# A change to a kernel

A Trainium2 kernel in raw Bass. Each change is traced through the code before it is run; then its result is given, and at the end why.

## The inputs

From the reference program:

~~~python
kernel_name = 'mk_xattn_ffn_d1_seqx_r8_f024b9'
~~~

The reference program's inputs, by name, type and shape:

~~~text
x: float32 [8, 256, 256]
ctx_512: float32 [8, 64, 64]
L0_xattn_Wq: float32 [256, 256]
L0_xattn_Wkv_expand: float32 [512, 64]
L0_xattn_Wout: float32 [256, 256]
L0_ffn_w1: float32 [1024, 256]
L0_ffn_g1: float32 [256]
L0_ffn_w2: float32 [1024, 256]
L0_ffn_g2: float32 [256]
L0_ffn_w3: float32 [256, 1024]
L0_ffn_g3: float32 [1024]
~~~

## The kernel

This version passes the check below. Parts that the changes do not touch are left out, as marked.

~~~python
import concourse.bass as bass
from concourse import mybir
from contextlib import ExitStack
fp32 = mybir.dt.float32
bf16 = mybir.dt.bfloat16
i16 = mybir.dt.int16
ALU = mybir.AluOpType
ACT = mybir.ActivationFunctionType
AX = mybir.AxisListType
P = 128
ROUND = 1.5 * 2.0 ** 23
INT_BIAS = 0x4080
MASKED = -3.0e38
def need(engine, semaphore, value):
    if isinstance(value, int) and value <= 0:
        return
    engine.wait_ge(semaphore, value)
def build_program(nc, x_d, ctx_d, wq_d, wkv_d, wout_d, w1_d, g1_d, w2_d, g2_d, w3_d, g3_d, out_d):
    B, S, D = x_d.shape
    SK, L = ctx_d.shape[1:]
    H = w1_d.shape[0]
    NH = 16
    HD = D // NH
    TB = S // P
    DC = D // P
    HC = H // P
    HPC = NH // DC
    PR = HPC // 2
    BD = TB * D
    NT = B * TB
    WN = H * D // P
    BLK = WN // P
    stack = ExitStack()
    with stack:
        def sb(name, shape, dt=fp32):
            return stack.enter_context(nc.sbuf_tensor(name, shape, dt))
        def bank(name, columns=512):
            return stack.enter_context(nc.psum_tensor(name, [P, columns], fp32))
        def sem(name):
            return stack.enter_context(nc.semaphore(name))
        x_sb = sb("x_sb", [P, NT * D])
        wq_in = sb("wq_in", [P, DC, D])
        wout_in = sb("wout_in", [P, DC, D])
# ... lines 44 to 46 left out
        g12 = sb("g12", [P, 2, D])
# ... lines 48 to 55 left out
        woutT = sb("woutT", [P, DC, D])
# ... lines 57 to 91 left out
        bank4, bank5, bank6, bank7 = bank("bank4"), bank("bank5"), bank("bank6"), bank("bank7")
        halves = (bank6, bank7)
        down_banks = (bank4, bank7)
        x0_in, x_in, wq_ld, ctx_ld, wkv_ld, wout_ld, w_ld, g_ld = map(sem, (
            "x0_in", "x_in", "wq_ld", "ctx_ld", "wkv_ld", "wout_ld", "w_ld", "g_ld"))
        ones_set, const_set, ident_set, cast_set = map(sem, (
            "ones_set", "const_set", "ident_set", "cast_set"))
        wqT_done, ctxT_done, wkvT_done, kT_done, v_done, woutT_done = map(sem, (
            "wqT_done", "ctxT_done", "wkvT_done", "kT_done", "v_done", "woutT_done"))
        wqT_set, ctxT_set, wkvT_set, kT_set, v_set, woutT_set = map(sem, (
            "wqT_set", "ctxT_set", "wkvT_set", "kT_set", "v_set", "woutT_set"))
# ... lines 103 to 106 left out
        scores_done, max_ready, shifted, probs_ready, sums_ready, recip_ready = map(sem, (
            "scores_done", "max_ready", "shifted", "probs_ready", "sums_ready", "recip_ready"))
# ... lines 109 to 114 left out
        tanh_ready, tern_ready, wT_done, wT_ready = map(sem, (
            "tanh_ready", "tern_ready", "wT_done", "wT_ready"))
        def live(b):
            return not isinstance(b, int) or b < B
        xc = sb("xc", [P, TB, D])
        u = sb("u", [P, TB, 2, D])
        u_max = sb("u_max", [P, TB, 2])
        fb_bn = sb("fb_bn", [P, TB, 6])
        fb_mv = sb("fb_mv", [P, TB, 2])
# ... lines 124 to 129 left out
        qs_x = sb("qs_x", [P, TB, 2])
        dq_x = sb("dq_x", [P, B * TB * 2])
        d2_x = sb("d2_x", [P, B * TB * 2])
        round_c = sb("round_c", [P, 2])
        q_x = sb("q_x", [P, TB, 2, D])
# ... lines 135 to 139 left out
        c_h = sb("c_h", [P, 2, H])
# ... lines 141 to 146 left out
        qs_h = sb("qs_h", [P, 2])
        dq_h = sb("dq_h", [P, 2])
        q_h = sb("q_h", [P, 2, H])
        hT = sb("hT", [P, 2, HC, P], bf16)
        y = sb("y", [P, 2, D])
        b_bn, b_stats, xc_ready, u_ready, b_ve, b_a, u_max_ready = map(sem, (
            "b_bn", "b_stats", "xc_ready", "u_ready", "b_ve", "b_a", "u_max_ready"))
        um_scaled, mx_ready, rmx_ready, qsx_ready, dqx_ready, d2x_ready = map(sem, (
            "um_scaled", "mx_ready", "rmx_ready", "qsx_ready", "dqx_ready", "d2x_ready"))
        qx_ready, xT_done, xqT_ready = map(sem, ("qx_ready", "xT_done", "xqT_ready"))
        up1_done, up2_done, gate_ready, hh_ready, sq_ready, c_ready, cm_ready = map(sem, (
            "up1_done", "up2_done", "gate_ready", "hh_ready", "sq_ready", "c_ready", "cm_ready"))
        ms_ready, r_ready, ah_ready, mh_ready, rmh_ready, qsh_ready, dqh_ready = map(sem, (
            "ms_ready", "r_ready", "ah_ready", "mh_ready", "rmh_ready", "qsh_ready", "dqh_ready"))
        qh_ready, hT_done, hT_ready, down_done, y_ready = map(sem, (
            "qh_ready", "hT_done", "hT_ready", "down_done", "y_ready"))
        stored = (sem("stored_even"), sem("stored_odd"))
        def low_half(ap):
            return ap.bitcast(bf16).rearrange("p (n two) -> p n two", two=2)[:, :, 0]
        def schedule(engine, slot):
            for T in range(1, 2 * TB):
                slot(T, T % TB, T // TB)
            with engine.Fori(2, B - 2) as j:
                for t in range(TB):
                    slot(TB * j + t, t, j)
            for T in range(NT - 2 * TB, NT + 2):
                slot(T, T % TB, T // TB)
        def live_tile(T):
            return not isinstance(T, int) or 0 <= T < NT
        def tile_cols(b, t, n=D):
            return bass.ds(b * BD + t * D, n)
        with nc.Block() as block:
            @block.sync
            def _(sp):
                def load_x(b0, n):
                    return sp.dma_start(
                        x_sb[:, b0 * BD:(b0 + n) * BD].rearrange("p (n d) -> p n d", d=D),
                        x_d[b0:b0 + n].rearrange("b (t p) d -> p (b t) d", p=P))
# ... lines 185 to 196 left out
                def store(T, t):
                    need(sp, y_ready, T + 1)
                    sp.dma_start(out_d.rearrange("b s d -> (b s) d")[bass.ds(T * P, P), :],
                                 y[:, t, :]).then_inc(stored[t], 16)
# ... lines 201 to 206 left out
            def _(pool):
# ... lines 208 to 262 left out
                keys(0)
                pool.wait_ge(v_set, 1)
                values(0)
                norm(1)
                keys(1)
                norm(2)
                pool.wait_ge(v_set, 4)
                def iteration(j):
                    if live(j + 3):
                        norm(j + 3)
                    if live(j + 2):
                        keys(j + 2)
                    if live(j + 1):
                        values(j + 1)
                def factor(b):
                    need(pool, b_stats, b + 1)
                    g.tensor_tensor(out=fb_ve[:], in0=fb_mv[:, :, 1], in1=one_eps[:], op=ALU.mult).then_inc(b_ve, 1)
                    need(pool, b_ve, 2 * b + 1)
                    g.tensor_tensor(out=fb_ve[:], in0=fb_ve[:], in1=eps_eps[:], op=ALU.add).then_inc(b_ve, 1)
                    need(pool, b_ve, 2 * b + 2)
                    g.tensor_tensor(out=fb_a[:], in0=fb_ve[:], in1=neg_half[:], op=ALU.pow).then_inc(b_a, 1)
                def scaled(b):
                    need(pool, xc_ready, b + 1)
                    need(pool, qx_ready, 2 * b)
                    for t in range(TB):
                        last = g.tensor_tensor(out=u[:, t, :, :],
                                               in0=xc[:, t, :].unsqueeze(1).to_broadcast([P, 2, D]),
                                               in1=g12[:], op=ALU.mult)
                    last.then_inc(u_ready, 1)
                def root(T, t):
                    need(pool, ms_ready, T + 1)
                    g.tensor_tensor(out=r_h[:, t:t + 1], in0=ms_h[:, t:t + 1], in1=neg_half[:, 0:1],
                                    op=ALU.pow).then_inc(r_ready, 1)
                    need(pool, r_ready, T + 1)
                    g.tensor_tensor(out=a_h[:, t:t + 1], in0=r_h[:, t:t + 1], in1=dq_x[:, bass.ds(2 * T + 1, 1)],
                                    op=ALU.mult).then_inc(ah_ready, 1)
                def gained(T, t):
                    need(pool, hh_ready, T + 1)
                    g.tensor_tensor(out=c_h[:, t, :], in0=hh[:, t, :], in1=g3b[:], op=ALU.mult).then_inc(c_ready, 1)
                def slot(T, t, b):
                    if live_tile(T):
                        gained(T, t)
                        root(T, t)
                    if t == 1 and live(b + 2):
                        factor(b + 2)
                        scaled(b + 2)
                iteration(0)
                with pool.Fori(1, 4) as j:
                    iteration(j)
                iteration(4)
                iteration(5)
                pool.wait_ge(g_ld, 48)
                factor(0)
                scaled(0)
                iteration(6)
                factor(1)
                scaled(1)
                slot(0, 0, 0)
                schedule(pool, slot)
            @block.tensor
            def _(pe):
                def transpose(out, in_, n=P):
                    return nc.tensor.matmul(out, in_, ident[0:n, 0:n], is_transpose=True, start=True, stop=True)
                pe.wait_ge(ident_set, 1)
                def square_T(bank_, w):
                    for kc in range(DC):
                        for oc in range(DC):
                            last = transpose(bank_[:, (kc * DC + oc) * P:(kc * DC + oc + 1) * P],
                                             w[:, oc, kc * P:(kc + 1) * P])
                    return last
                def values_of(b):
                    for n in range(2):
                        last = nc.tensor.matmul((bank4 if b % 4 == 0 else bank7)[:, n * D:(n + 1) * D], ctxT[:, b + n, :, :],
                                                wkvT[:, D:2 * D], start=True, stop=True)
                    last.then_inc(v_done, 1)
                def normT(b):
                    need(pe, n_ready, b + 1)
                    for kc in range(DC):
                        for t in range(TB):
                            last = transpose(bank6[:, kc * S + t * P:kc * S + (t + 1) * P],
                                             nrm[:, t, kc * P:(kc + 1) * P])
                    last.then_inc(nT_done, 1)
# ... lines 345 to 352 left out
                def scores(b):
                    need(pe, shifted, 2 * b)
                    for c in range(DC):
                        nc.tensor.matmul(wide[:, c * 512:(c + 1) * 512], ident_h[:], mask_h[:],
                                         start=True, stop=False)
                    need(pe, qT_ready, b + 1)
                    need(pe, kp_ready, b + 1)
                    for t in range(TB):
                        for c in range(DC):
                            n = t * DC + c
                            last = nc.tensor.matmul(wide[:, n * 512:(n + 1) * 512], qT[:, c, t * P:(t + 1) * P],
                                                    k_diag[:, c, :, :], start=(t == 1), stop=True)
                        last.then_inc(scores_done, 1)
                def probs_T(b, t):
                    need(pe, probs_ready, 2 * b + t + 1)
                    if t == 0 and live(b + 2):
                        need(pe, nT_ready, b + 3)
                    for g in range(2):
                        if t == 1:
                            need(pe, pT_ready, 4 * b + g + 1)
                        for i in range(PR):
                            n = g * PR + i
                            last = transpose(halves[g][:, i * P:(i + 1) * P], probs[:, t, n * P:(n + 1) * P])
                        last.then_inc(pT_done, 1)
                def weigh(b):
                    need(pe, pT_ready, 4 * b + 4)
                    need(pe, vp_ready, b + 1)
                    need(pe, bank4_free, b + 1)
                    for c in range(DC):
                        for r in range(PR):
                            last = nc.tensor.matmul(bank4[32 * r:32 * r + 32, c * S:(c + 1) * S],
                                                    v_pair[:, c * PR + r, :, :], probsT[:, c * PR + r, :],
                                                    start=True, stop=True)
                    last.then_inc(pv_done, 1)
                def recip_T(b):
                    need(pe, recip_wide, b + 1)
                    if live(b + 2):
                        need(pe, qT_ready, b + 3)
                    for c in range(DC):
                        for t in range(TB):
                            last = transpose(bank5[:, c * S + t * P:c * S + (t + 1) * P], recip_w[:, t, c * P:(c + 1) * P])
                    last.then_inc(rT_done, 1)
                def project(b):
                    need(pe, attnT_ready, b + 1)
                    for t in range(TB):
                        for c in range(DC):
                            last = nc.tensor.matmul(bank4[:, t * D:(t + 1) * D], attnT[:, c, t * P:(t + 1) * P],
                                                    woutT[:, c, :], start=(c == 0), stop=(c == DC - 1))
                    last.then_inc(wo_done, 1)
                def weights_T(i):
                    need(pe, tern_ready, i + 1)
                    for n in range(BLK):
                        last = nc.tensor.matmul(wide[:].bitcast(bf16)[:, n * P:(n + 1) * P],
                                                w_tern[:, n * P:(n + 1) * P], ident_h[:],
                                                is_transpose=True, start=True, stop=True)
                    last.then_inc(wT_done, 1)
# ... lines 409 to 435 left out
                pe.wait_ge(v_set, 2)
                values_of(4)
                values_of(6)
                pe.wait_ge(wout_ld, 16)
                square_T(bank6, wout_in).then_inc(woutT_done, 1)
                pe.wait_ge(woutT_set, 1)
                normT(2)
                def iteration(j, i=None):
                    first = isinstance(j, int) and j == 0
                    if live(j + 1):
                        scores(j + 1)
                    if first:
                        pe.wait_ge(v_set, 4)
                    probs_T(j, 0)
                    if not first:
                        project(j - 1)
                    probs_T(j, 1)
                    if live(j + 2):
                        query(j + 2)
                    weigh(j)
                    if i is not None:
                        need(pe, shifted, 2 * j + 4)
                        weights_T(i)
                    recip_T(j)
                    if live(j + 3):
                        normT(j + 3)
                    if i is not None:
                        need(pe, wT_ready, i + 1)
# ... lines 464 to 471 left out
                def transposed(bank_, q, n):
                    return nc.tensor.matmul(bank_[:].bitcast(bf16)[:, n * P:(n + 1) * P], low_half(q), ident_h[:],
                                            is_transpose=True, start=True, stop=True)
                def tokens_T(b):
                    need(pe, xqT_ready, b)
                    for t in range(TB):
                        need(pe, qx_ready, 2 * b + t + 1)
                        for w in range(2):
                            for c in range(DC):
                                last = transposed(bank6, q_x[:, t, w, c * P:(c + 1) * P], (t * 2 + w) * DC + c)
                    last.then_inc(xT_done, 1)
                def up(T, t, b):
                    for w, done in ((0, up1_done), (1, up2_done)):
                        if w == 0:
                            need(pe, xqT_ready, b + 1)
                            need(pe, gate_ready, T)
                        else:
                            need(pe, hh_ready, T)
                        w_cols = wT[:, w * WN:(w + 1) * WN].rearrange("p (n c k) -> p n c k", c=DC, k=P)
                        for n in range(H // 512):
                            for c in range(DC):
                                last = nc.tensor.matmul(wide[:, (w * 2 + n) * 512:(w * 2 + n + 1) * 512],
                                                        xqT[:, t, w, c, :], w_cols[:, 4 * n:4 * n + 4, c, :],
                                                        start=(c == 0), stop=(c == DC - 1))
                        last.then_inc(done, 1)
                def hidden_T(T, t):
                    need(pe, qh_ready, T + 1)
                    for n in range(HC):
                        last = transposed(bank5, q_h[:, t, n * P:(n + 1) * P], n)
                    last.then_inc(hT_done, 1)
                def down(T, t):
                    need(pe, hT_ready, T + 1)
                    need(pe, y_ready, T - 1)
                    w_cols = wT[:, 2 * WN:3 * WN].rearrange("p (o n k) -> p n o k", o=DC, k=P)
                    for n in range(HC):
                        last = nc.tensor.matmul(down_banks[t][:, 0:D], hT[:, t, n, :], w_cols[:, n, :, :],
                                                start=(n == 0), stop=(n == HC - 1))
                    last.then_inc(down_done, 1)
                def slot(T, t, b):
                    if live_tile(T + 1):
                        up(T + 1, 1 - t, b + t)
                    if live_tile(T - 1):
                        hidden_T(T - 1, 1 - t)
                    if t == 0 and live(b + 1):
                        tokens_T(b + 1)
                    if live_tile(T - 1):
                        down(T - 1, 1 - t)
                iteration(6)
                tokens_T(0)
                need(pe, xqT_ready, 1)
                probs_T(7, 0)
                project(6)
                probs_T(7, 1)
                need(pe, shifted, 2 * B)
                up(0, 0, 0)
                weigh(7)
                recip_T(7)
                slot(0, 0, 0)
                project(7)
                need(pe, bank4_free, B + 1)
                schedule(pe, slot)
            @block.scalar
            def _(act):
                a = nc.scalar
                def normalise(b):
                    need(act, nb_done, 2 * b + 2)
                    need(act, nT_done, b)
                    for t in range(TB):
                        last = a.activation(nrm[:, t, :], x_sb[:, tile_cols(b, t)], ACT.Identity,
                                            scale=ln_rstd[:, t:t + 1], bias=ln_nb[:, t:t + 1])
                    last.then_inc(n_ready, 1)
                def norm_T_copy(b):
                    need(act, nT_done, b + 1)
                    a.copy(nT[:].rearrange("p c s -> p (c s)"), bank6[:]).then_inc(nT_ready, 1)
                def query_copy(b):
                    need(act, q_done, b + 1)
                    need(act, scores_done, 2 * b)
                    a.copy(qT[:].rearrange("p c s -> p (c s)"), bank5[:]).then_inc(qT_ready, 1)
                def probs_T_copy(b, t):
                    for g in range(2):
                        need(act, pT_done, 4 * b + 2 * t + g + 1)
                        a.copy(probsT[:, g * PR:(g + 1) * PR, t * P:(t + 1) * P],
                               halves[g][:].rearrange("p (n s) -> p n s", s=P)).then_inc(pT_ready, 1)
                def recip_widen(b):
                    need(act, recip_ready, b + 1)
                    a.copy(recip_w[:].rearrange("p t (n d) -> p (t n) d", d=HD),
                           recip[:].rearrange("p t n -> p (t n)").unsqueeze(2).to_broadcast(
                               [P, TB * NH, HD])).then_inc(recip_wide, 1)
                def recip_T_copy(b):
                    need(act, rT_done, b + 1)
                    a.copy(recipT[:].rearrange("p c s -> p (c s)"), bank5[:]).then_inc(rT_ready, 1)
                def exponentials(b, t):
                    need(act, shifted, 2 * b + t + 1)
                    a.activation(probs[:, t, :], probs[:, t, :], ACT.Exp).then_inc(probs_ready, 1)
                def abs_sums(i):
                    a.activation(wT[:, bass.ds(i * WN, WN)], w_in[:, bass.ds(i * WN, WN)], ACT.Abs,
                                 accum_out=abs_sum[:, bass.ds(i, 1)]).then_inc(abs_done, 1)
                def weight_tanh(i):
                    a.activation(w_tanh[:], w_in[:, bass.ds(i * WN, WN)], ACT.Tanh,
                                 scale=w_inv[:, bass.ds(i, 1)]).then_inc(tanh_ready, 1)
                act.dma_start(wq_in[:], wq_d.rearrange("(n p) l -> p n l", p=P)).then_inc(wq_ld, 16)
                normalise(0)
                norm_T_copy(0)
                query_copy(0)
                act.wait_ge(kT_done, 1)
                a.copy(kT[:, 1, :], wide[:, 1536:2048]).then_inc(kT_set, 1)
                act.wait_ge(x_in, 16)
                normalise(1)
                norm_T_copy(1)
                query_copy(1)
                for n, bank_ in ((4, bank4), (6, bank7)):
                    act.wait_ge(v_done, n // 2 + 1)
                    a.copy(v_all[:, n:n + 2, :].rearrange("p b d -> p (b d)"), bank_[:]).then_inc(v_set, 1)
                exponentials(0, 0)
                act.wait_ge(woutT_done, 1)
                a.copy(woutT[:].rearrange("p c s -> p (c s)"), bank6[:]).then_inc(woutT_set, 1)
                exponentials(0, 1)
                normalise(2)
                def iteration(j, meanwhile=None):
                    if not isinstance(j, int) or j:
                        recip_T_copy(j - 1)
                    if live(j + 2):
                        norm_T_copy(j + 2)
                    if meanwhile is not None:
                        meanwhile()
                    recip_widen(j)
                    probs_T_copy(j, 0)
                    probs_T_copy(j, 1)
                    if live(j + 3):
                        normalise(j + 3)
                    if live(j + 2):
                        query_copy(j + 2)
                    if live(j + 1):
                        exponentials(j + 1, 0)
                        exponentials(j + 1, 1)
                def all_abs_sums():
                    act.wait_ge(w_ld, 48)
                    for i in range(3):
                        abs_sums(i)
                iteration(0, all_abs_sums)
                act.wait_ge(inv_ready, 1)
                with act.Fori(1, 4) as j:
                    iteration(j, lambda: weight_tanh(j - 1))
                iteration(4)
                act.wait_ge(ln_in, 1)
                a.activation(w_ln[:], w_ln[:], ACT.Ln).then_inc(ln_out, 1)
                iteration(5)
                act.wait_ge(const_set, 3)
                def quantise(b):
                    need(act, u_ready, b + 1)
                    need(act, qsx_ready, b + 1)
                    need(act, xT_done, b)
                    for t in range(TB):
                        for w in range(2):
                            last = a.activation(q_x[:, t, w, :], u[:, t, w, :], ACT.Identity,
                                                scale=qs_x[:, t, w:w + 1], bias=round_c[:, 0:1])
                        last.then_inc(qx_ready, 1)
                def tokens_T_copy(b):
                    need(act, xT_done, b + 1)
                    need(act, up2_done, 2 * b)
                    a.activation(xqT[:].rearrange("p t w c k -> p (t w c k)"), bank6[:].bitcast(i16), ACT.Identity,
                                 bias=round_c[:, 1:2]).then_inc(xqT_ready, 1)
                def silu(T, t, b):
                    need(act, up1_done, T + 1)
                    need(act, dqx_ready, b + 1)
                    a.activation(gate[:, t, :], wide[:, 0:H], ACT.Silu,
                                 scale=dq_x[:, bass.ds(2 * T, 1)]).then_inc(gate_ready, 1)
                def square(T, t):
                    need(act, hh_ready, T + 1)
                    a.activation(sq_junk[:], hh[:, t, :], ACT.Square,
                                 accum_out=sum_sq[:, t:t + 1]).then_inc(sq_ready, 1)
                def hidden_T_copy(T, t):
                    need(act, hT_done, T + 1)
                    a.activation(hT[:, t, :, :].rearrange("p n k -> p (n k)"), bank5[:].bitcast(i16), ACT.Identity,
                                 bias=round_c[:, 1:2]).then_inc(hT_ready, 1)
                def slot(T, t, b):
                    if t == 1 and live(b + 1):
                        tokens_T_copy(b + 1)
                    if live_tile(T):
                        square(T, t)
                    if live_tile(T + 1):
                        silu(T + 1, 1 - t, b + t)
                    if t == 0 and live(b + 1):
                        quantise(b + 1)
                    if live_tile(T - 1):
                        hidden_T_copy(T - 1, 1 - t)
                iteration(6, lambda: quantise(0))
                tokens_T_copy(0)
                iteration(7)
                silu(0, 0, 0)
                recip_T_copy(7)
                slot(0, 0, 0)
                schedule(act, slot)
            @block.vector
            def _(dve):
                v = nc.vector
                def measure(b):
                    need(dve, stats_done, b)
                    need(dve, nb_done, 2 * b)
                    for t in range(TB):
                        v.bn_stats(ln_bn[:, t, :], x_sb[:, tile_cols(b, t)]).then_inc(bn_done, 1)
                    need(dve, bn_done, 2 * b + 2)
                def aggregate(b):
                    for t in range(TB):
                        last = v.bn_aggr(ln_mv[:, t, :], ln_bn[:, t, :])
                    last.then_inc(stats_done, 1)
                def by_head(ap, t):
                    return ap[:].rearrange("p (t n k) -> p t n k", t=TB, k=SK)[:, t, :, :]
# ... lines 680 to 689 left out
                def sums(b, between=None):
                    for t in range(TB):
                        if t == 1 and between is not None:
                            between()
                        need(dve, probs_ready, 2 * b + t + 1)
                        v.tensor_reduce(out=row_sum[:, t, :], in_=probs[:, t, :].rearrange("p (n k) -> p n k", k=SK),
                                        op=ALU.add, axis=AX.X).then_inc(sums_ready, 1)
                    need(dve, sums_ready, 2 * b + 2)
                    v.reciprocal(recip[:], row_sum[:]).then_inc(recip_ready, 1)
                def divide(b):
                    need(dve, pv_done, b + 1)
                    need(dve, rT_ready, b + 1)
                    v.tensor_tensor(attnT[:].rearrange("p c s -> p (c s)"), bank4[:],
                                    recipT[:].rearrange("p c s -> p (c s)"), ALU.mult).then_inc(attnT_ready, 1)
                def residual(b):
                    need(dve, wo_done, b + 1)
                    cols = bass.ds(b * BD, BD)
                    v.tensor_tensor(x_sb[:, cols], bank4[:], x_sb[:, cols], ALU.add).then_inc(bank4_free, 1)
                def ternary(i):
                    need(dve, tanh_ready, i + 1)
                    v.tensor_scalar(w_tern[:], w_tanh[:], ROUND, ROUND, ALU.add, ALU.subtract).then_inc(tern_ready, 1)
                def weights_T_copy(i):
                    need(dve, wT_done, i + 1)
                    v.tensor_copy(wT[:, bass.ds(i * WN, WN)], wide[:].bitcast(bf16)[:, 0:WN]).then_inc(wT_ready, 1)
# ... lines 714 to 745 left out
                def iteration(j, i=None, meanwhile=None):
                    first = isinstance(j, int) and j == 0
                    if not first:
                        divide(j - 1)
                    sums(j)
                    if i is not None:
                        ternary(i)
                    if meanwhile is not None:
                        meanwhile()
                    if live(j + 3):
                        measure(j + 3)
                    if live(j + 1):
                        maximum(j + 1, 0)
                    if live(j + 3):
                        aggregate(j + 3)
                    if live(j + 1):
                        maximum(j + 1, 1)
                    if not first:
                        residual(j - 1)
                    if live(j + 1):
                        shift(j + 1, 0)
                        shift(j + 1, 1)
                    if i is not None:
                        weights_T_copy(i)
# ... lines 770 to 772 left out
                def step(instruction):
                    steps[0] += 1
                    instruction.then_inc(ws_step, 1)
                    dve.wait_ge(ws_step, steps[0])
# ... lines 777 to 791 left out
                v.scalar_tensor_tensor(out=w_ln[:], in0=w_s[:], scalar=1.0, in1=one_minus, op0=ALU.add,
                                       op1=ALU.mult).then_inc(ln_in, 1)
                def measure_sum(b):
                    need(dve, b_stats, b)
                    for t in range(TB):
                        v.bn_stats(fb_bn[:, t, :], x_sb[:, tile_cols(b, t)]).then_inc(b_bn, 1)
                    need(dve, b_bn, 2 * b + 2)
                def centre(b):
                    for t in range(TB):
                        last = v.bn_aggr(fb_mv[:, t, :], fb_bn[:, t, :])
                    last.then_inc(b_stats, 1)
                    need(dve, b_stats, b + 1)
                    for t in range(TB):
                        last = v.tensor_scalar(xc[:, t, :], x_sb[:, tile_cols(b, t)], fb_mv[:, t, 0:1], None,
                                               ALU.subtract)
                    last.then_inc(xc_ready, 1)
                def token_max(b):
                    need(dve, u_ready, b + 1)
                    v.tensor_reduce(out=u_max[:], in_=u[:], op=ALU.max, axis=AX.X,
                                    apply_absolute_value=True).then_inc(u_max_ready, 1)
                def scales_1(b):
                    need(dve, b_a, b + 1)
                    need(dve, u_max_ready, b + 1)
                    v.tensor_tensor(m_x[:], u_max[:], fb_a[:].unsqueeze(2).to_broadcast([P, TB, 2]),
                                    ALU.mult).then_inc(um_scaled, 1)
                def scales_2(b):
                    need(dve, um_scaled, b + 1)
                    v.tensor_scalar(m_x[:], m_x[:], 1e-4, None, ALU.max).then_inc(mx_ready, 1)
                def scales_3(b):
                    need(dve, mx_ready, b + 1)
                    v.reciprocal(rm_x[:], m_x[:]).then_inc(rmx_ready, 1)
                    v.tensor_tensor(dq_x[:, bass.ds(b * 2 * TB, 2 * TB)].rearrange("p (t w) -> p t w", w=2), m_x[:],
                                    w_ath[:, 0:2].unsqueeze(1).to_broadcast([P, TB, 2]),
                                    ALU.mult).then_inc(dqx_ready, 1)
                def scales_4(b):
                    cols = bass.ds(b * 2 * TB, 2 * TB)
                    need(dve, rmx_ready, b + 1)
                    v.scalar_tensor_tensor(out=qs_x[:], in0=rm_x[:], scalar=127.0,
                                           in1=fb_a[:].unsqueeze(2).to_broadcast([P, TB, 2]), op0=ALU.mult,
                                           op1=ALU.mult).then_inc(qsx_ready, 1)
                    need(dve, dqx_ready, b + 1)
                    v.scalar_tensor_tensor(out=d2_x[:, cols], in0=dq_x[:, cols], scalar=1.0 / H, in1=dq_x[:, cols],
                                           op0=ALU.mult, op1=ALU.mult).then_inc(d2x_ready, 1)
                def gated(T, t):
                    need(dve, gate_ready, T + 1)
                    need(dve, up2_done, T + 1)
                    v.tensor_tensor(hh[:, t, :], gate[:, t, :], wide[:, H:2 * H], ALU.mult).then_inc(hh_ready, 1)
                def mean_square(T, t):
                    need(dve, sq_ready, T + 1)
                    v.tensor_scalar(ms_h[:, t:t + 1], sum_sq[:, t:t + 1], d2_x[:, bass.ds(2 * T + 1, 1)], 1e-8,
                                    ALU.mult, ALU.add).then_inc(ms_ready, 1)
                def hidden_max(T, t):
                    need(dve, c_ready, T + 1)
                    v.tensor_reduce(out=c_max[:, t:t + 1], in_=c_h[:, t, :], op=ALU.max, axis=AX.X,
                                    apply_absolute_value=True).then_inc(cm_ready, 1)
# ... lines 847 to 851 left out
                def hidden_recip(T, t):
                    one = slice(t, t + 1)
                    need(dve, mh_ready, T + 1)
                    v.reciprocal(rm_h[:, one], m_h[:, one]).then_inc(rmh_ready, 1)
                    v.tensor_scalar(dq_h[:, one], m_h[:, one], w_ath[:, 2:3], None, ALU.mult).then_inc(dqh_ready, 1)
                def hidden_scale(T, t):
                    one = slice(t, t + 1)
                    need(dve, rmh_ready, T + 1)
                    v.tensor_scalar(qs_h[:, one], rm_h[:, one], a_h[:, one], 127.0, ALU.mult, ALU.mult).then_inc(qsh_ready, 1)
                def quantise(T, t):
                    need(dve, qsh_ready, T + 1)
                    need(dve, hT_done, T - 1)
                    v.tensor_scalar(q_h[:, t, :], c_h[:, t, :], qs_h[:, t:t + 1], ROUND + INT_BIAS, ALU.mult,
                                    ALU.add).then_inc(qh_ready, 1)
                def finish(T, t, b):
                    need(dve, down_done, T + 1)
                    need(dve, dqh_ready, T + 1)
                    need(dve, stored[t], 16 * b)
                    v.scalar_tensor_tensor(out=y[:, t, :], in0=down_banks[t][:, 0:D], scalar=dq_h[:, t:t + 1],
                                           in1=x_sb[:, bass.ds(T * D, D)], op0=ALU.mult,
                                           op1=ALU.add).then_inc(y_ready, 1)
                def slot(T, t, b):
                    front = t == 0 and live(b + 1)
                    if live_tile(T):
                        gated(T, t)
                    if live_tile(T - 1):
                        hidden_clip(T - 1, 1 - t)
                    if front:
                        token_max(b + 1)
                    if t == 1 and live(b + 2):
                        measure_sum(b + 2)
                    if live_tile(T - 1):
                        hidden_recip(T - 1, 1 - t)
                    if live_tile(T - 2):
                        finish(T - 2, t, b - 1)
                    if front:
                        scales_1(b + 1)
                    if t == 1 and live(b + 2):
                        centre(b + 2)
                    if live_tile(T - 1):
                        hidden_scale(T - 1, 1 - t)
                        if front:
                            scales_2(b + 1)
                        quantise(T - 1, 1 - t)
                    elif front:
                        scales_2(b + 1)
                    if front:
                        scales_3(b + 1)
                    if live_tile(T):
                        mean_square(T, t)
                    if front:
                        scales_4(b + 1)
                    if live_tile(T):
                        hidden_max(T, t)
                def front_end(b):
                    token_max(b)
                    scales_1(b)
                    scales_2(b)
                    scales_3(b)
                    scales_4(b)
                def log_branch():
                    dve.wait_ge(ln_out, 1)
                    step(v.tensor_scalar(log, w_ln[:], 0.5, None, ALU.mult))
                    step(v.tensor_tensor(diff, poly, log, ALU.subtract))
                    step(v.tensor_tensor(diff, diff, small, ALU.mult))
                    step(v.tensor_tensor(w_ath[:], log, diff, ALU.add))
                    v.tensor_scalar(w_ath[:], w_ath[:], 1.0 / 127, None, ALU.mult).then_inc(ath_ready, 1)
                iteration(5, meanwhile=log_branch)
                measure_sum(0)
                centre(0)
                dve.wait_ge(ath_ready, 1)
                iteration(6, meanwhile=lambda: front_end(0))
                measure_sum(1)
                centre(1)
                divide(6)
                sums(7)
                residual(6)
                slot(0, 0, 0)
                divide(7)
                residual(7)
                schedule(dve, slot)
_INS = ["x", "ctx_512", "L0_xattn_Wq", "L0_xattn_Wkv_expand", "L0_xattn_Wout", "L0_ffn_w1", "L0_ffn_g1",
        "L0_ffn_w2", "L0_ffn_g2", "L0_ffn_w3", "L0_ffn_g3"]
def kernel(**inputs):
# ... lines 936 to 940 left out
    for name in _INS:
        a = np.ascontiguousarray(inputs[name])
        arrays[f"in_{name}"] = a
        args.append(nc.dram_tensor(f"in_{name}", a.shape, mybir.dt.from_np(a.dtype), kind="ExternalInput").ap())
    out = nc.dram_tensor("out", inputs["x"].shape, fp32, kind="ExternalOutput").ap()
# ... lines 946 to 949 left out
~~~

## The check

Each version is built for the chip and then run in the instruction-level simulator with its race detector on. The run must end, and the outputs must be finite and agree with the reference within bounds. A version can fail by a data race, a semaphore race, a deadlock, NaN or inf, wrong values, a read of memory that it has not written, or a refusal by the build. The simulator fills memory that was never written with NaN and refuses most reads of bytes that still belong to an earlier tile.

## Change 1, to the kernel above

~~~diff
--- before.py
+++ after.py
@@ -116,7 +116,6 @@
             "tanh_ready", "tern_ready", "wT_done", "wT_ready"))
         def live(b):
             return not isinstance(b, int) or b < B
-        xc = sb("xc", [P, TB, D])
         u = sb("u", [P, TB, 2, D])
         u_max = sb("u_max", [P, TB, 2])
         fb_bn = sb("fb_bn", [P, TB, 6])
@@ -149,8 +148,8 @@
         q_h = sb("q_h", [P, 2, H])
         hT = sb("hT", [P, 2, HC, P], bf16)
         y = sb("y", [P, 2, D])
-        b_bn, b_stats, xc_ready, u_ready, b_ve, b_a, u_max_ready = map(sem, (
-            "b_bn", "b_stats", "xc_ready", "u_ready", "b_ve", "b_a", "u_max_ready"))
+        b_bn, b_stats, u_ready, b_ve, b_a, u_max_ready = map(sem, (
+            "b_bn", "b_stats", "u_ready", "b_ve", "b_a", "u_max_ready"))
         um_scaled, mx_ready, rmx_ready, qsx_ready, dqx_ready, d2x_ready = map(sem, (
             "um_scaled", "mx_ready", "rmx_ready", "qsx_ready", "dqx_ready", "d2x_ready"))
         qx_ready, xT_done, xqT_ready = map(sem, ("qx_ready", "xT_done", "xqT_ready"))
@@ -281,14 +280,6 @@
                     g.tensor_tensor(out=fb_ve[:], in0=fb_ve[:], in1=eps_eps[:], op=ALU.add).then_inc(b_ve, 1)
                     need(pool, b_ve, 2 * b + 2)
                     g.tensor_tensor(out=fb_a[:], in0=fb_ve[:], in1=neg_half[:], op=ALU.pow).then_inc(b_a, 1)
-                def scaled(b):
-                    need(pool, xc_ready, b + 1)
-                    need(pool, qx_ready, 2 * b)
-                    for t in range(TB):
-                        last = g.tensor_tensor(out=u[:, t, :, :],
-                                               in0=xc[:, t, :].unsqueeze(1).to_broadcast([P, 2, D]),
-                                               in1=g12[:], op=ALU.mult)
-                    last.then_inc(u_ready, 1)
                 def root(T, t):
                     need(pool, ms_ready, T + 1)
                     g.tensor_tensor(out=r_h[:, t:t + 1], in0=ms_h[:, t:t + 1], in1=neg_half[:, 0:1],
@@ -298,6 +289,7 @@
                                     op=ALU.mult).then_inc(ah_ready, 1)
                 def gained(T, t):
                     need(pool, hh_ready, T + 1)
+                    need(pool, qh_ready, T - 1)
                     g.tensor_tensor(out=c_h[:, t, :], in0=hh[:, t, :], in1=g3b[:], op=ALU.mult).then_inc(c_ready, 1)
                 def slot(T, t, b):
                     if live_tile(T):
@@ -305,7 +297,6 @@
                         root(T, t)
                     if t == 1 and live(b + 2):
                         factor(b + 2)
-                        scaled(b + 2)
                 iteration(0)
                 with pool.Fori(1, 4) as j:
                     iteration(j)
@@ -313,10 +304,8 @@
                 iteration(5)
                 pool.wait_ge(g_ld, 48)
                 factor(0)
-                scaled(0)
                 iteration(6)
                 factor(1)
-                scaled(1)
                 slot(0, 0, 0)
                 schedule(pool, slot)
             @block.tensor
@@ -436,15 +425,12 @@
                 pe.wait_ge(v_set, 2)
                 values_of(4)
                 values_of(6)
-                pe.wait_ge(wout_ld, 16)
-                square_T(bank6, wout_in).then_inc(woutT_done, 1)
-                pe.wait_ge(woutT_set, 1)
-                normT(2)
                 def iteration(j, i=None):
                     first = isinstance(j, int) and j == 0
                     if live(j + 1):
                         scores(j + 1)
                     if first:
+                        normT(2)
                         pe.wait_ge(v_set, 4)
                     probs_T(j, 0)
                     if not first:
@@ -457,6 +443,10 @@
                         need(pe, shifted, 2 * j + 4)
                         weights_T(i)
                     recip_T(j)
+                    if first:
+                        pe.wait_ge(wout_ld, 16)
+                        square_T(bank6, wout_in).then_inc(woutT_done, 1)
+                        pe.wait_ge(woutT_set, 1)
                     if live(j + 3):
                         normT(j + 3)
                     if i is not None:
@@ -496,6 +486,7 @@
                         last.then_inc(done, 1)
                 def hidden_T(T, t):
                     need(pe, qh_ready, T + 1)
+                    need(pe, hT_ready, T)
                     for n in range(HC):
                         last = transposed(bank5, q_h[:, t, n * P:(n + 1) * P], n)
                     last.then_inc(hT_done, 1)
@@ -508,26 +499,24 @@
                                                 start=(n == 0), stop=(n == HC - 1))
                     last.then_inc(down_done, 1)
                 def slot(T, t, b):
+                    if t == 1 and live(b + 1):
+                        tokens_T(b + 1)
+                    if live_tile(T - 2):
+                        down(T - 2, t)
                     if live_tile(T + 1):
                         up(T + 1, 1 - t, b + t)
                     if live_tile(T - 1):
                         hidden_T(T - 1, 1 - t)
-                    if t == 0 and live(b + 1):
-                        tokens_T(b + 1)
-                    if live_tile(T - 1):
-                        down(T - 1, 1 - t)
                 iteration(6)
-                tokens_T(0)
-                need(pe, xqT_ready, 1)
                 probs_T(7, 0)
                 project(6)
                 probs_T(7, 1)
-                need(pe, shifted, 2 * B)
+                weigh(7)
+                tokens_T(0)
+                recip_T(7)
                 up(0, 0, 0)
-                weigh(7)
-                recip_T(7)
+                project(7)
                 slot(0, 0, 0)
-                project(7)
                 need(pe, bank4_free, B + 1)
                 schedule(pe, slot)
             @block.scalar
@@ -583,8 +572,6 @@
                     act.wait_ge(v_done, n // 2 + 1)
                     a.copy(v_all[:, n:n + 2, :].rearrange("p b d -> p (b d)"), bank_[:]).then_inc(v_set, 1)
                 exponentials(0, 0)
-                act.wait_ge(woutT_done, 1)
-                a.copy(woutT[:].rearrange("p c s -> p (c s)"), bank6[:]).then_inc(woutT_set, 1)
                 exponentials(0, 1)
                 normalise(2)
                 def iteration(j, meanwhile=None):
@@ -604,11 +591,14 @@
                     if live(j + 1):
                         exponentials(j + 1, 0)
                         exponentials(j + 1, 1)
-                def all_abs_sums():
+                def first_abs_sums():
                     act.wait_ge(w_ld, 48)
-                    for i in range(3):
-                        abs_sums(i)
-                iteration(0, all_abs_sums)
+                    abs_sums(0)
+                iteration(0, first_abs_sums)
+                abs_sums(1)
+                abs_sums(2)
+                act.wait_ge(woutT_done, 1)
+                a.copy(woutT[:].rearrange("p c s -> p (c s)"), bank6[:]).then_inc(woutT_set, 1)
                 act.wait_ge(inv_ready, 1)
                 with act.Fori(1, 4) as j:
                     iteration(j, lambda: weight_tanh(j - 1))
@@ -617,15 +607,11 @@
                 a.activation(w_ln[:], w_ln[:], ACT.Ln).then_inc(ln_out, 1)
                 iteration(5)
                 act.wait_ge(const_set, 3)
-                def quantise(b):
-                    need(act, u_ready, b + 1)
-                    need(act, qsx_ready, b + 1)
-                    need(act, xT_done, b)
-                    for t in range(TB):
-                        for w in range(2):
-                            last = a.activation(q_x[:, t, w, :], u[:, t, w, :], ACT.Identity,
-                                                scale=qs_x[:, t, w:w + 1], bias=round_c[:, 0:1])
-                        last.then_inc(qx_ready, 1)
+                def quantise(T, t):
+                    need(act, qsh_ready, T + 1)
+                    need(act, hT_done, T - 1)
+                    a.activation(q_h[:, t, :], c_h[:, t, :], ACT.Identity, scale=qs_h[:, t:t + 1],
+                                 bias=round_c[:, 0:1]).then_inc(qh_ready, 1)
                 def tokens_T_copy(b):
                     need(act, xT_done, b + 1)
                     need(act, up2_done, 2 * b)
@@ -645,21 +631,29 @@
                     a.activation(hT[:, t, :, :].rearrange("p n k -> p (n k)"), bank5[:].bitcast(i16), ACT.Identity,
                                  bias=round_c[:, 1:2]).then_inc(hT_ready, 1)
                 def slot(T, t, b):
+                    if live_tile(T - 2):
+                        hidden_T_copy(T - 2, t)
+                    if live_tile(T):
+                        square(T, t)
                     if t == 1 and live(b + 1):
                         tokens_T_copy(b + 1)
-                    if live_tile(T):
-                        square(T, t)
                     if live_tile(T + 1):
                         silu(T + 1, 1 - t, b + t)
-                    if t == 0 and live(b + 1):
-                        quantise(b + 1)
                     if live_tile(T - 1):
-                        hidden_T_copy(T - 1, 1 - t)
-                iteration(6, lambda: quantise(0))
+                        quantise(T - 1, 1 - t)
+                recip_T_copy(5)
+                recip_widen(6)
+                probs_T_copy(6, 0)
+                probs_T_copy(6, 1)
+                exponentials(7, 0)
+                recip_T_copy(6)
+                exponentials(7, 1)
+                probs_T_copy(7, 0)
+                probs_T_copy(7, 1)
                 tokens_T_copy(0)
-                iteration(7)
+                recip_widen(7)
+                recip_T_copy(7)
                 silu(0, 0, 0)
-                recip_T_copy(7)
                 slot(0, 0, 0)
                 schedule(act, slot)
             @block.vector
@@ -792,19 +786,20 @@
                 v.scalar_tensor_tensor(out=w_ln[:], in0=w_s[:], scalar=1.0, in1=one_minus, op0=ALU.add,
                                        op1=ALU.mult).then_inc(ln_in, 1)
                 def measure_sum(b):
-                    need(dve, b_stats, b)
                     for t in range(TB):
                         v.bn_stats(fb_bn[:, t, :], x_sb[:, tile_cols(b, t)]).then_inc(b_bn, 1)
                     need(dve, b_bn, 2 * b + 2)
-                def centre(b):
+                def aggregate_sum(b):
                     for t in range(TB):
                         last = v.bn_aggr(fb_mv[:, t, :], fb_bn[:, t, :])
                     last.then_inc(b_stats, 1)
+                def centre(b):
                     need(dve, b_stats, b + 1)
                     for t in range(TB):
-                        last = v.tensor_scalar(xc[:, t, :], x_sb[:, tile_cols(b, t)], fb_mv[:, t, 0:1], None,
-                                               ALU.subtract)
-                    last.then_inc(xc_ready, 1)
+                        last = v.scalar_tensor_tensor(
+                            out=u[:, t, :, :], in0=x_sb[:, tile_cols(b, t)].unsqueeze(1).to_broadcast([P, 2, D]),
+                            scalar=fb_mv[:, t, 0:1], in1=g12[:], op0=ALU.subtract, op1=ALU.mult)
+                    last.then_inc(u_ready, 1)
                 def token_max(b):
                     need(dve, u_ready, b + 1)
                     v.tensor_reduce(out=u_max[:], in_=u[:], op=ALU.max, axis=AX.X,
@@ -832,6 +827,14 @@
                     need(dve, dqx_ready, b + 1)
                     v.scalar_tensor_tensor(out=d2_x[:, cols], in0=dq_x[:, cols], scalar=1.0 / H, in1=dq_x[:, cols],
                                            op0=ALU.mult, op1=ALU.mult).then_inc(d2x_ready, 1)
+                def quantise(b):
+                    need(dve, qsx_ready, b + 1)
+                    need(dve, xT_done, b)
+                    for t in range(TB):
+                        for w in range(2):
+                            last = v.tensor_scalar(q_x[:, t, w, :], u[:, t, w, :], qs_x[:, t, w:w + 1],
+                                                   ROUND + INT_BIAS, ALU.mult, ALU.add)
+                        last.then_inc(qx_ready, 1)
                 def gated(T, t):
                     need(dve, gate_ready, T + 1)
                     need(dve, up2_done, T + 1)
@@ -858,11 +861,6 @@
                     one = slice(t, t + 1)
                     need(dve, rmh_ready, T + 1)
                     v.tensor_scalar(qs_h[:, one], rm_h[:, one], a_h[:, one], 127.0, ALU.mult, ALU.mult).then_inc(qsh_ready, 1)
-                def quantise(T, t):
-                    need(dve, qsh_ready, T + 1)
-                    need(dve, hT_done, T - 1)
-                    v.tensor_scalar(q_h[:, t, :], c_h[:, t, :], qs_h[:, t:t + 1], ROUND + INT_BIAS, ALU.mult,
-                                    ALU.add).then_inc(qh_ready, 1)
                 def finish(T, t, b):
                     need(dve, down_done, T + 1)
                     need(dve, dqh_ready, T + 1)
@@ -880,27 +878,25 @@
                         token_max(b + 1)
                     if t == 1 and live(b + 2):
                         measure_sum(b + 2)
+                        aggregate_sum(b + 2)
                     if live_tile(T - 1):
                         hidden_recip(T - 1, 1 - t)
-                    if live_tile(T - 2):
-                        finish(T - 2, t, b - 1)
                     if front:
                         scales_1(b + 1)
+                    if live_tile(T - 1):
+                        hidden_scale(T - 1, 1 - t)
+                    if front:
+                        scales_2(b + 1)
                     if t == 1 and live(b + 2):
                         centre(b + 2)
-                    if live_tile(T - 1):
-                        hidden_scale(T - 1, 1 - t)
-                        if front:
-                            scales_2(b + 1)
-                        quantise(T - 1, 1 - t)
-                    elif front:
-                        scales_2(b + 1)
-                    if front:
-                        scales_3(b + 1)
                     if live_tile(T):
                         mean_square(T, t)
                     if front:
+                        scales_3(b + 1)
                         scales_4(b + 1)
+                        quantise(b + 1)
+                    if live_tile(T - 2):
+                        finish(T - 2, t, b - 1)
                     if live_tile(T):
                         hidden_max(T, t)
                 def front_end(b):
@@ -909,6 +905,7 @@
                     scales_2(b)
                     scales_3(b)
                     scales_4(b)
+                    quantise(b)
                 def log_branch():
                     dve.wait_ge(ln_out, 1)
                     step(v.tensor_scalar(log, w_ln[:], 0.5, None, ALU.mult))
@@ -917,17 +914,21 @@
                     step(v.tensor_tensor(w_ath[:], log, diff, ALU.add))
                     v.tensor_scalar(w_ath[:], w_ath[:], 1.0 / 127, None, ALU.mult).then_inc(ath_ready, 1)
                 iteration(5, meanwhile=log_branch)
+                dve.wait_ge(g_ld, 48)
                 measure_sum(0)
+                aggregate_sum(0)
                 centre(0)
                 dve.wait_ge(ath_ready, 1)
-                iteration(6, meanwhile=lambda: front_end(0))
+                iteration(6)
+                divide(6)
+                front_end(0)
+                residual(6)
+                sums(7)
                 measure_sum(1)
+                aggregate_sum(1)
                 centre(1)
-                divide(6)
-                sums(7)
-                residual(6)
+                divide(7)
                 slot(0, 0, 0)
-                divide(7)
                 residual(7)
                 schedule(dve, slot)
 _INS = ["x", "ctx_512", "L0_xattn_Wq", "L0_xattn_Wkv_expand", "L0_xattn_Wout", "L0_ffn_w1", "L0_ffn_g1",
~~~

### Trace

1. The diff, in order.
- `xc`, `xc_ready` and Pool's `scaled` go. `gained` gains `need(pool, qh_ready, T - 1)`.
- PE: `normT(2)` moves into iteration 0, and the `wout_in` transpose through bank6 follows `recip_T(0)`. `hidden_T` gains `need(pe, hT_ready, T)`. `slot` becomes tokens_T (t=1), down(T-2), up(T+1), hidden_T(T-1). The tail is reordered and `need(pe, shifted, 2 * B)` goes.
- ACT: the woutT copy and `abs_sums(1)`, `abs_sums(2)` move after iteration 0. `quantise` now handles q_h. Slot and tail are reordered.
- DVE: `aggregate_sum` is split out, `centre` writes `u`, and `quantise(b)` writes q_x. The `b_stats` wait leaves `measure_sum`. `finish` moves later, and the tail is rewritten.

2. Sizes. Calls ending at b=7 give B=8, with TB=2 and NT=16. Bank5 holds DC*S columns, so DC=2 and S=D=256. Memory shrinks by `xc`, so no space question arises.

3. Iteration 0, bank6. Can `normT(2)` overwrite unread data? It waits n_ready 3. ACT runs `normalise(2)` after `norm_T_copy(1)`, which read the last printed contents. `probs_T(0,0)` then waits nT_ready 3. `weigh(0)` waits pT_ready 4, so bank6 has been copied before `square_T(bank6, wout_in)`. PE waits woutT_set before `normT(3)`, and `project(0)` comes later still.

4. Deadlock there? PE stands at woutT_set. ACT must first pass `exponentials(1, 1)`, which needs shifted 4. DVE's shift(1) needs scores(1), which PE issued first, and `query_copy(2)` needs query(2), also already issued. ACT proceeds. The abs_done consumer is among the omitted lines; nothing printed puts it inside DVE's iteration 0.

5. `u`. The STT has out [P,2,D], in0 broadcast to [P,2,D], in1 g12 [P,2,D] and a [P,1] scalar. The result is (x - mean)*g, as before. g12's bytes are covered by `dve.wait_ge(g_ld, 48)`, the same count Pool used. The mean is covered by `need(dve, b_stats, b + 1)`.

6. May `centre(2)` in slot 1 overwrite `u` while `quantise(1)` from slot 0 reads it? Both are DVE. The Trainium skill's VectorE page calls the queue strict FIFO and has the next operation start only after the pipe empties. Its warning concerns read-after-write, whereas this is write-after-read; what orders it is that `centre(2)` waits b_stats 3, raised by a `bn_aggr` that DVE issued after `quantise(1)`. The read-after-write pairs, u to token_max and qs_x to quantise, have u_ready and qsx_ready waits.

7. Removed `need(dve, b_stats, b)`. fb_bn(1) is written after `centre(0)` waited b_stats 1, and in general `centre(b-1)` carries the same value. fb_mv: `aggregate_sum(b+2)` in the odd slot follows `scales_1(b+1)`, which waited b_a b+2, so Pool's factor has finished; `token_max(b+1)` waited u_ready for the DVE reader. fb_a: factor(1) waits b_stats 2, after front_end(0), whose quantise waited qsx_ready. Closed.

8. ACT's q_h quantisation. c_h arrives through c_ready, cm_ready, mh, rmh and qsh_ready (hidden_clip, the middle link, is omitted). Can Pool rewrite c_h[t] for T before quantise(T-2) has read it? `need(pool, qh_ready, T - 1)` blocks it: T=2 waits 1. qs_h[t] is now read across engines. hidden_scale(2) needs hidden_recip(2), behind c_ready 3, behind Pool's wait for qh_ready 1. That covers it, and a_h too. q_h itself waits hT_done T-1.

9. Arithmetic. ACT uses one fused rounding and DVE's q_x now takes two. The scalar is the same ROUND+INT_BIAS, and the i16 subtraction is unchanged. A tie may move by one quantum, nothing more.

10. Tail, by hand. PE iteration 6 ends with recip_T(6). ACT runs recip_T_copy(5), widen(6), copies(6), exp(7,0), recip_T_copy(6), exp(7,1). DVE iteration 6 gives shifted 16, then divide(6) gets pv_done 7 and rT_ready 7. front_end(0) gets b_a 1 from Pool and yields qx_ready 2. PE project(6) has attnT_ready 7, residual(6) yields bank4_free for weigh(7), and sums(7) gives recip_ready 8.
`tokens_T(0)` writes bank6 after weigh waited pT_ready 32. ACT copies it, widens 7, and recip_T(7) passes. up(0) has xqT_ready 1. divide(7), project(7) and residual(7) follow, with up(0) before project(7) needing nothing from either. No cycle.

11. The dropped `shifted` wait: does up(0) overwrite `wide` under DVE's shift(7)? probs_T(7,1) waits probs_ready 16, whose `exponentials(7, 1)` waited shifted 16. That wait orders it.

12. recipT and recip_w: recip_T_copy(6) waits rT_done 7, after PE's project(5), hence after divide(5). widen(7) follows recip_T_copy(6), so PE has read recip_w(6).

13. Slots 0 to 2. Slot 0: up(1) takes gate_ready 1 and hh_ready 1; DVE quantise(1) takes xT_done 1. Slot 1: tokens_T(1) takes xqT_ready 1 and qx_ready 4. ACT's copy takes up2_done 2, then up(2) takes xqT_ready 2. hidden_T(0) waits qh_ready 1, which ACT issues after silu(2); silu(2) needs only up(2), issued earlier on PE. Slot 2: ACT copies hidden 0 first, down(0) takes hT_ready 1, and finish(0) takes down_done 1.

14. Middle slot T=6. down(4) takes hT_ready 5 and y_ready 3. finish(4) waits down_done 5. hidden_T(5) waits hT_ready 5, so bank5 is free: down(4), earlier in the same slot, already waits the same value. hT[t] is rewritten after hT_done, behind the older down on PE. gate[t] for tile T is protected by up(T-1)'s hh_ready wait.

15. End. T=13 issues tokens_T(7). T=16 runs quantise(15), hidden_T(15) and down(14). T=17 runs the last copy, down(15) and finish(15). All 16 tiles are stored. The Fori covers j=2..5, so b+2 reaches 7 at most.

16. Down banks: bank4 is first written by down(0) after bank4_free 9. Bank7's probabilities were copied by pT_ready 32. finish(T-2) is ordered before down(T) by y_ready.

17. Weighing. No fault was followed to a failure. The riskiest new access is Pool's write of c_h beside ACT's read, closed by `need(pool, qh_ready, T - 1)`; next comes `wide` under up(0), closed through probs_ready 16. Residual doubt lies in the omitted abs_done consumer and in same-engine checks. The forecast is that it should pass.

Verdict before the run: it passes the check (chance of passing: 85 in 100).

### Result

The version passed the check.

## Why change 1 passed

A near version failed with a data race:

~~~text
RaceCondition: Single-core race (core 0)
WRITE(c_h) without proper synchronization with prior op READ(c_h) which is Activation instruction #116, but this WRITE is only synchronized with Activation instructions through #115.
Prior Instruction I-1477 : ACT Activation wait:S[qsh_ready]>=1 out=[dt.float32@q_h_set:[[2048, 128], [1, 1024]]] in=[dt.float32@c_h_set:[[2048, 128], [1, 1024]], dt.float32@round_c_set:[[2, 128], [1, 1]], dt.float32@qs_h_set:[[2, 128], [1, 1]], 0] func=ActivationFunctionType.Identity  update:S[qh_ready]++1
[cut]
~~~

From that version to this one (the hunks that bear on the fault; 4 others are left out):

~~~diff
--- before.py
+++ after.py
@@ -290,4 +290,5 @@
                 def gained(T, t):
                     need(pool, hh_ready, T + 1)
+                    need(pool, qh_ready, T - 1)
                     g.tensor_tensor(out=c_h[:, t, :], in0=hh[:, t, :], in1=g3b[:], op=ALU.mult).then_inc(c_ready, 1)
                 def slot(T, t, b):
~~~

The change moves the read of `c_h` from the Vector `quantise` to ACT's. In the old code, DVE's quantise of tile 0 stood ahead of `gated` for tile 2 in the same queue, so Pool's `need(pool, hh_ready, T + 1)` also covered that read.

ACT's slot 1 now issues `silu(2)` and only then `quantise(0)`. `gated(2)` waits for `gate_ready` 3, so `hh_ready` 3 proves ACT's progress only through `silu(2)`. Both tiles use `c_h[:, 0, :]`. `need(pool, qh_ready, T - 1)` closes this: for T=2 it waits for value 1, which is ACT's completed tile 0 quantise.

In the hunk printed, the near version lacks exactly that line. Its message names a WRITE of `c_h` against ACT instruction #116, a read with `qsh_ready>=1` and `qh_ready` as its update, and ordering only through #115. The read is therefore `quantise(0)`. The unnamed write is likely Pool's `gained(2)`, and #115 is likely `silu(2)`, the instruction just ahead in ACT's slot.

The deciding rule comes from the message: a write on another engine must be synchronised with the reader's engine through the prior read, as the old `hh_ready` wait was by queue order, and reaching the instruction before it is not enough. Four further hunks of the near diff are left out, and the printed part of the message names nothing beyond `c_h`.

The trace in hindsight. The forecast was right. Step 8 decided it: it asked whether Pool could rewrite `c_h` for T before `quantise(T-2)` had read it, and closed this with the added wait, value 1 at T=2. The near run confirms that hazard.

Step 6 is false in one phrase: "has the next operation start only after the pipe empties". The VectorE page adds that an operation which is not held starts earlier. The words "strict FIFO" are not on that page either; they stand on the PSUM and TensorE pages. What supports it is `centre(2)`'s own wait for `b_stats` 3, raised by a `bn_aggr` that DVE issued after `quantise(1)`.

Step 13 is false in saying that `silu(2)` "needs only up(2)": it also waits `need(act, dqx_ready, b + 1)`, value 2. The `scales_3(1)` call in DVE's slot 0 supplies that value, ahead of the `quantise(1)` that `tokens_T(1)` waits for, so the conclusion stands.

The other values recount correctly, among them `pT_ready` 32, `probs_ready` 16, `bank4_free` 9 and `qx_ready` 4. Step 4 rested on an unseen `abs_done` consumer, and step 8 partly on the omitted `hidden_clip`. The pass settles both doubts for the simulator; the chip was not run.

To carry over. When a buffer's reader moves to another engine, recheck the next writer's waits: a semaphore that covered the old reader through queue order may reach only the instruction before the new one.
